# A change to a kernel

A Trainium2 kernel in raw Bass. Each change is traced through the code before it is run; then its result is given, and at the end why.

## The inputs

The reference program's inputs, by name, type and shape:

~~~text
x: float32 [2, 128, 256]
ctx_2048: float32 [2, 2048, 256]
mask_BxS2_bk0: bool [2, 2048]
L0_attn_in_proj_w: float32 [256, 1024]
L0_attn_conv_w: float32 [512, 1, 4]
L0_attn_conv_b: float32 [512]
L0_attn_x_proj_w: float32 [512, 160]
L0_attn_dt_proj_w: float32 [128, 512]
L0_attn_dt_proj_b: float32 [512]
L0_attn_out_proj_w: float32 [512, 256]
L0_attn_A_log: float32 [512, 16]
L0_attn_D_param: float32 [512]
L0_ffn_gate_w: float32 [16, 256]
L0_ffn_w13: float32 [16, 352, 256]
L0_ffn_w2: float32 [16, 256, 176]
L0_ffn_sw13: float32 [704, 256]
L0_ffn_sw2: float32 [256, 352]
~~~

## The kernel

This version passes the check below. Parts that the changes do not touch are left out, as marked.

~~~python
from contextlib import ExitStack
import concourse.bass as bass
from concourse import mybir
F32 = mybir.dt.float32
BF16 = mybir.dt.bfloat16
U8 = mybir.dt.uint8
ALU = mybir.AluOpType
ACT = mybir.ActivationFunctionType
AX = mybir.AxisListType
def build(nc, x, ctx_t, ctx_n, mask, in_w, chan, x_w, dt_w, out_w, gate_w, w13, w2, out):
    P = 128
    B, T, D = x.shape
    KEYS = ctx_n.shape[1]
    KD = D // P
    KB = KEYS // 512
    C = out_w.shape[0]
    CT = C // P
    R = dt_w.shape[0]
    N = (x_w.shape[1] - R) // 2
    TAPS = 4
    E = gate_w.shape[1]
    PAIRS = w13.shape[0]
    I = w13.shape[3] // 2
    TOPK = 6
    HC = [(0, P), (P, P), (2 * P, 2 * I - 2 * P)]
    SCALE = float(D) ** -0.5
    LN_EPS, RMS_EPS = 1e-5, 1e-6
    MASKED = -1e30
    NBC = 2 * N * T // 512
    with ExitStack() as ctx:
# ... lines 31 to 34 left out
        def sem(name):
            return ctx.enter_context(nc.semaphore(name))
        work = psum("work", [P, 4, 512])
        tr_ps = psum("tr_ps", [P, 512])
        xt_ps = psum("xt_ps", [P, 512])
        tok_ps = psum("tok_ps", [P, 512])
        acc_ps = psum("acc_ps", [P, 512])
# ... lines 42 to 47 stand in the diff
        ctx_len = KD * KEYS
        def ctxT_sb(b):
            return big[:, 2 * b * ctx_len:(2 * b + 1) * ctx_len].rearrange("p (c k) -> p c k", c=KD)
        def ctxN_sb(b):
            return big[:, (2 * b + 1) * ctx_len:(2 * b + 2) * ctx_len].rearrange("p (c d) -> p c d", d=D)
        def w13_sb(p):
            n = KD * 4 * I
            return big[:, p * n:(p + 1) * n].rearrange("p (c e i) -> p c e i", c=KD, e=2)
        def w2_off(p):
            return w13_len + (PAIRS - 1 - p) * 3 * D
        def w2_sb(p):
            return big[:, w2_off(p):w2_off(p) + 3 * D].rearrange("p (c d) -> p c d", c=3)
        inw_sb = sb("inw_sb", [P, KD, 2 * C])
        xw_sb = sb("xw_sb", [P, CT, R + 2 * N])
        dtw_sb = sb("dtw_sb", [P, C])
# ... lines 63 to 66 left out
        half_sb = sb("half_sb", [P, CT, TAPS + 1])
        negA_sb = sb("negA_sb", [P, CT, N])
        ones_bf = sb("ones_bf", [1, P], BF16)
        ident = sb("ident", [P, P])
        ident_bf = sb("ident_bf", [P, P], BF16)
        pick = sb("pick", [3 * 2 * N, 2 * N], BF16)
# ... lines 73 to 83 left out
        xT_sb = sb("xT_sb", [P, B, KD, T])
        probs = sb("probs", [P, 2, KEYS])
        p_sb = probs[:, 0, :]
        pT_sb = probs[:, 1, :].rearrange("p (c t) -> p c t", t=T)
        bc0 = sb("bc0", [P, 2 * N * T])
        bc_sb = [bc0[:, :], probs[:, :, :].rearrange("p a k -> p (a k)")]
        mx4 = sb("mx4", [P, B, KB])
# ... lines 91 to 97 left out
        hpad = sb("hpad", [P, CT, T + TAPS - 1])
        cg = sb("cg", [P, CT, T])
        th = sb("th", [P, CT, T])
        thg = sb("thg", [P, CT, T])
        z_sb = sb("z_sb", [P, CT, T])
        u_sb = sb("u_sb", [P, B, CT, T])
# ... lines 104 to 108 left out
        rr = sb("rr", [P, B, 3])
        dtn = sb("dtn", [P, R])
        dtT = sb("dtT", [P, T])
        bcn = sb("bcn", [P, 2, N])
        bcr = sb("bcr", [P, 2, N])
        parts = sb("parts", [P, 3, 2, N], BF16)
        partsT = sb("partsT", [3 * 2 * N, T], BF16)
        dA = sb("dA", [P, 2, N, T])
        st = sb("st", [P, 2, N, T])
        mask_u8 = st[0:1, 0].rearrange("p n t -> p (n t)")[:, 0:B * KEYS // 4].bitcast(U8)
        y_sb = sb("y_sb", [P, T])
# ... lines 120 to 124 left out
        mask_sb = ffn_buf[0:1, 0:B * KEYS // 2].bitcast(BF16)
# ... lines 126 to 136 left out
        cw = sb("cw", [P, B, E + 2])
        ld_x, ld_mask, ld_inw, ld_chan = sem("ld_x"), sem("ld_mask"), sem("ld_inw"), sem("ld_chan")
# ... lines 139 to 156 stand in the diff
                tke_ready tkr_ready cw_ready cw_const sentinel
                gu_ready tg_ready t1_ready hf_ready tr_ready hT_ready w2_done fin_ready""".split():
            s[name] = sem(name)
        bn_done = [sem(f"bn_done{l}") for l in range(3)]
        var_ready = [sem(f"var_ready{l}") for l in range(3)]
        ve_ready = [sem(f"ve_ready{l}") for l in range(3)]
        rstd_ready = [sem(f"rstd_ready{l}") for l in range(3)]
# ... lines 164 to 169 stand in the diff
            def load_ctx(b):
                src = ctx_t[b].rearrange("(c p) k -> p c k", p=P)
                for j in range(KB):
                    sp.dma_start(ctxT_sb(b)[:, :, j * 512:(j + 1) * 512],
                                 src[:, :, j * 512:(j + 1) * 512]).then_inc(ld_ctxT[b][j], 16)
                nat = ctx_n[b].rearrange("(c p) d -> p c d", p=P)
                half = KEYS // P // 2
                for j in range(2):
                    sp.dma_start(ctxN_sb(b)[:, j * half:(j + 1) * half, :],
                                 nat[:, j * half:(j + 1) * half, :]).then_inc(ld_ctxN[b][j], 16)
            sp.dma_start(x_sb[:, :, :], x.rearrange("b t d -> t b d")).then_inc(ld_x, 16)
            sp.dma_start(mask_u8[:, :], mask).then_inc(ld_mask, 16)
            load_ctx(0)
            sp.dma_start(inw_sb[:, :, :], in_w.rearrange("(c p) n -> p c n", p=P)).then_inc(ld_inw, 16)
            sp.dma_start(chan_sb[:, :, :], chan).then_inc(ld_chan, 16)
            sp.dma_start(xw_sb[:, :, :], x_w.rearrange("(c p) n -> p c n", p=P)).then_inc(ld_xw, 16)
            sp.dma_start(dtw_sb[:, :], dt_w).then_inc(ld_dtw, 16)
            load_ctx(1)
# ... lines 188 to 199 stand in the diff
            early2 = [p for p in range(PAIRS) if w2_off(p) >= 4 * ctx_len]
            for p in early:
# ... lines 202 to 204 left out
            sp.wait_ge(s["readout_ready"], 2)
            for p in range(PAIRS):
# ... lines 207 to 215 left out
        def _(pool):
# ... lines 217 to 223 left out
            def rsqrt_var(l, b):
                pool.wait_ge(var_ready[l], b + 1)
                g.tensor_scalar(ve[:, b, l:l + 1], mv[:, b, l, 1:2], LN_EPS, None, ALU.add).then_inc(ve_ready[l], 1)
                pool.wait_ge(ve_ready[l], b + 1)
                g.tensor_tensor(rstd[:, b, l:l + 1], ve[:, b, l:l + 1], neghalf[:, 0:1],
                                ALU.pow).then_inc(rstd_ready[l], 1)
            def rsqrt_rms(b):
                pool.wait_ge(s["ss_ready"], 3 * (b + 1))
                g.tensor_scalar(sse[:, b, :], ss[:, b, :], RMS_EPS, None, ALU.add).then_inc(s["sse_ready"], 1)
                pool.wait_ge(s["sse_ready"], b + 1)
                g.tensor_tensor(rr[:, b, :], sse[:, b, :], neghalf[:, :], ALU.pow).then_inc(s["rr_ready"], 1)
# ... lines 235 to 244 stand in the diff
            rsqrt_var(0, 0)
# ... lines 246 to 260 stand in the diff
            a = nc.scalar
            def xT_copy(l, b):
                act.wait_ge(xT_psum[l], b + 1)
                a.copy(xT_sb[:, b].rearrange("p c t -> p (c t)"), xt_ps[:, 0:D]).then_inc(xT_ready[l], 1)
            def softmax_exp(b):
                act.wait_ge(s["nm_ready"], b + 1)
                for j in range(KB):
                    a.activation(p_sb[:, j * 512:(j + 1) * 512], work[:, j, :], ACT.Exp, bias=nm[:, b:b + 1],
                                 scale=SCALE, accum_out=sum4[:, b, j:j + 1]).then_inc(s["probs_ready"], 1)
# ... lines 270 to 307 stand in the diff
                    act.wait_ge(s["dt_ready"], b + 1)
                if k >= 2:
                    act.wait_ge(s["scan_done"], k - 1)
                for n in range(N):
                    last = a.activation(dA[:, k % 2, n, 1:T], dt_sb[:, b, i, 1:T], ACT.Exp,
                                        scale=negA_sb[:, i, n:n + 1])
                last.then_inc(s["dA_ready"], 1)
            def gate_exp(b):
                act.wait_ge(s["nlg_ready"], b + 1)
                a.activation(ex[:, :], lg_ps, ACT.Exp, bias=nlg[:, b:b + 1],
                             accum_out=exs[:, :]).then_inc(s["ex_ready"], 1)
            def ffn_tanh(b, p):
                for e in range(2):
                    k = 2 * (PAIRS * b + p) + e
# ... lines 322 to 324 left out
                    a.activation(tg[:, k % 4, :], work[:, k % 4, 0:I], ACT.Tanh, scale=0.5).then_inc(s["tg_ready"], 1)
            def hT_copy(b, p):
                k = PAIRS * b + p
                act.wait_ge(s["tr_ready"], k + 1)
                if k >= 2:
                    act.wait_ge(s["w2_done"], k - 1)
                a.copy(hT[:, k % 2, 0:2 * P], tr_ps[:, 0:2 * P]).then_inc(s["hT_ready"], 1)
# ... lines 332 to 366 stand in the diff
            decays(1, 1)
            ffn_tanh(0, 0)
            for p in range(1, PAIRS):
# ... lines 370 to 373 left out
            hT_copy(0, PAIRS - 1)
            xT_copy(2, 1)
# ... lines 376 to 380 left out
            hT_copy(1, PAIRS - 1)
        @block.vector
        def _(dve):
# ... lines 384 to 388 left out
            def ln_apply(l, b, src):
                if l:
                    dve.wait_ge(xT_psum[l - 1], b + 1)
# ... lines 392 to 401 stand in the diff
                v.tensor_scalar(nm[:, b:b + 1], mx[:, b:b + 1], -SCALE, None, ALU.mult).then_inc(s["nm_ready"], 1)
                v.tensor_scalar(valid[:, b:b + 1], mx[:, b:b + 1], 0.1 * MASKED, None,
                                ALU.is_gt).then_inc(s["valid_ready"], 1)
            def pT_copy(b, j):
                dve.wait_ge(s["pT_psum"], KB * b + j + 1)
                v.tensor_copy(probs[:, 1, j * 512:(j + 1) * 512], work[:, j, :]).then_inc(s["pT_dve"], 1)
            def attn_sums(b):
                dve.wait_ge(s["probs_ready"], KB * (b + 1))
                v.reduce_sum(rsum[:, b:b + 1], sum4[:, b, :], AX.X).then_inc(s["sum_done"], 1)
# ... lines 411 to 414 left out
                v.tensor_tensor(rvalid[:, b:b + 1], rinv[:, b:b + 1], valid[:, b:b + 1],
                                ALU.mult).then_inc(s["rvalid_ready"], 1)
            def residual1(b):
                dve.wait_ge(s["readout_ready"], b + 1)
                dve.wait_ge(s["rvalid_ready"], b + 1)
                v.scalar_tensor_tensor(out=x1_sb[:, b, :], in0=ro_ps, scalar=rvalid[:, b:b + 1],
                                       in1=x_sb[:, b, :], op0=ALU.mult, op1=ALU.add).then_inc(s["x1_ready"], 1)
                dve.wait_ge(s["x1_ready"], b + 1)
                ln_stats(1, b, x1_sb[:, b, :])
# ... lines 424 to 452 stand in the diff
                v.tensor_copy(parts[:, 0], bcn[:, :, :]).then_inc(s["part0"], 1)
                dve.wait_ge(s["part0"], b + 1)
                v.tensor_tensor(bcr[:, :, :], bcn[:, :, :], parts[:, 0], ALU.subtract).then_inc(s["rest1"], 1)
                dve.wait_ge(s["rest1"], b + 1)
                v.tensor_copy(parts[:, 1], bcr[:, :, :]).then_inc(s["part1"], 1)
                dve.wait_ge(s["part1"], b + 1)
# ... lines 459 to 479 stand in the diff
                dve.wait_ge(s["q_ready"], b + 1)
                dve.wait_ge(s["ln_ready"], b + 1)
                v.tensor_tensor(dt_sb[:, b], z_sb[:, :, :], th[:, :, :], ALU.add).then_inc(s["dt_ready"], 1)
                dve.wait_ge(s["dt_ready"], b + 1)
                v.tensor_tensor(dtu_sb[:, b], dt_sb[:, b], u_sb[:, b], ALU.mult).then_inc(s["dtu_ready"], 1)
            def scan(b, i):
                k = CT * b + i
                cm = bc_sb[b][:, N * T:2 * N * T]
                flat = st[:, k % 2].rearrange("p n t -> p (n t)")
                dve.wait_ge(s["dA_ready"], k + 1)
                dve.wait_ge(s["dBu_ready"], k + 1)
                v.tensor_tensor_scan(flat, dA[:, k % 2].rearrange("p n t -> p (n t)"), flat, 0.0,
# ... lines 492 to 508 stand in the diff
            def residual2(b):
                dve.wait_ge(s["op_ready"], b + 1)
                v.tensor_tensor(x2_sb[:, b, :], op_ps, x1_sb[:, b, :], ALU.add).then_inc(s["x2_ready"], 1)
# ... lines 512 to 514 left out
            def route(b):
                dve.wait_ge(s["lg_ready"], b + 1)
                v.tensor_reduce(nlg[:, b:b + 1], lg_ps, AX.X, ALU.max, negate=True).then_inc(s["nlg_ready"], 1)
# ... lines 518 to 539 left out
            def ffn_h(b, p):
                if p == 0:
                    dve.wait_ge(s["cw_ready"], b + 1)
                k0 = 2 * (PAIRS * b + p)
                for k in (k0, k0 + 1):
                    dve.wait_ge(s["tg_ready"], k + 1)
                    v.scalar_tensor_tensor(out=tg[:, k % 4, :], in0=tg[:, k % 4, :], scalar=1.0,
                                           in1=work[:, k % 4, 0:I], op0=ALU.add, op1=ALU.mult)\
                        .then_inc(s["t1_ready"], 1)
                if k0 >= 4:
                    dve.wait_ge(s["tr_ready"], k0 // 2 - 1)
                for k in (k0, k0 + 1):
                    e = k - k0
                    dve.wait_ge(s["t1_ready"], k + 1)
                    v.scalar_tensor_tensor(out=h_sb[:, (k0 // 2) % 2, e * I:(e + 1) * I], in0=tg[:, k % 4, :],
                                           scalar=cw[:, b, 2 * p + e:2 * p + e + 1],
                                           in1=work[:, k % 4, I:2 * I], op0=ALU.mult, op1=ALU.mult)\
                        .then_inc(s["hf_ready"], 1)
            def finish(b):
                dve.wait_ge(s["w2_done"], PAIRS * (b + 1))
                v.tensor_tensor(fin_sb[:, b, :], acc_ps[:, b * D:(b + 1) * D], x2_sb[:, b, :],
                                ALU.add).then_inc(s["fin_ready"], 1)
            v.memset(ones_bf[:, :], 1.0).then_inc(s["ones_ready"], 1)
            v.memset(hpad[:, :, 0:TAPS - 1], 0.0).then_inc(s["pads_ready"], 1)
# ... lines 564 to 570 left out
            ln_stats(0, 1, x_sb[:, 1, :])
# ... lines 572 to 579 stand in the diff
            v.tensor_tensor(tmp_pick[:, :], ident[0:3 * Q, 0:Q], ident[0:3 * Q, Q:2 * Q],
                            ALU.add).then_inc(s["pick_half"], 1)
# ... lines 582 to 588 stand in the diff
            dve.wait_ge(ld_chan, 16)
            v.tensor_scalar(half_sb[:, :, :], chan_sb[:, :, 0:TAPS + 1], 0.5, None, ALU.mult)\
                .then_inc(s["half_ready"], 1)
# ... lines 592 to 629 stand in the diff
            residual2(1)
            finish(0)
            route(1)
            for p in range(PAIRS):
                ffn_h(1, p)
            finish(1)
        @block.tensor
        def _(pe):
            t_ = nc.tensor
            def xT(l, b):
                pe.wait_ge(xn_ready[l], b + 1)
                if l == 0 and b == 0:
                    pe.wait_ge(s["ident_ready"], 1)
# ... lines 643 to 720 stand in the diff
                pe.wait_ge(ld_outw, 16)
                for i in range(CT):
                    last = t_.matmul(op_ps, sg_sb[:, b, i, :], outw_sb[:, i, :], start=(i == 0), stop=(i == CT - 1))
                last.then_inc(s["op_ready"], 1)
            def router(b):
                xT(2, b)
                pe.wait_ge(xT_ready[2], b + 1)
                pe.wait_ge(ld_gw, 16)
# ... lines 729 to 747 stand in the diff
                    pe.wait_ge(s["hT_ready"], 2 * k)
# ... lines 749 to 756 stand in the diff
                    last = t_.matmul(acc_ps[:, b * D:(b + 1) * D], hT[0:m, k % 2, c * P:(c + 1) * P],
# ... lines 758 to 780 stand in the diff
    import concourse.bacc as bacc
    from concourse.bass_utils import run_bass_kernel_spmd as run
    a = {k: np.asarray(v) for k, v in inputs.items()}
    C = a["L0_attn_out_proj_w"].shape[0]
# ... lines 785 to 788 left out
    E, I2, D = a["L0_ffn_w13"].shape
    I = I2 // 2
    sw13 = a["L0_ffn_sw13"].reshape(2, 2, I, D).transpose(1, 0, 2, 3).reshape(2, I2, D)
    w13 = np.concatenate([a["L0_ffn_w13"], sw13], axis=0).reshape(-1, 2, I2, D).transpose(0, 3, 1, 2)
# ... lines 793 to 807 left out
~~~

## The check

Each version is built for the chip and then run in the instruction-level simulator with its race detector on. The run must end, and the outputs must be finite and agree with the reference within bounds. A version can fail by a data race, a semaphore race, a deadlock, NaN or inf, wrong values, a read of memory that it has not written, or a refusal by the build. The simulator fills memory that was never written with NaN and refuses most reads of bytes that still belong to an earlier tile. The race detector takes semaphore waits and drains, with what follows from them, as order. Queue order serves between TensorE's matmuls and transposes, except in the row-tile case below; on another engine it does not order a compute instruction's write after an earlier compute instruction's read, whatever the distance. It also counts as data races, when nothing orders them, two engines on one PSUM bank and 32-partition quadrant, reads included; two matmuls from different row tiles of one tiling mode into one bank and quadrant; and two Pool instructions in which different Q7 cores both read or both write the same 16 partitions, the cores being counted from each operand's start partition. A wait on an engine's compute instruction covers its earlier compute instructions. Most reads of SBUF or PSUM bytes last written under another tensor's name are refused, padding included.

## Change 1, to the kernel above

~~~diff
--- before.py
+++ after.py
@@ -42,6 +42,13 @@
         ro_ps = tok_ps[:, 0:D]
         op_ps = tok_ps[:, D:2 * D]
         lg_ps = xt_ps[:, 256:256 + E]
+        xp_ps = xt_ps[:, D:D + R + 2 * N]
+        h_ps = acc_ps
+        z_ps = acc_ps
+        gate_ps = tr_ps
+        dtT_ps = tr_ps[:, 0:T]
+        partsT_ps = tr_ps[0:6 * N, T:T + T // 2].bitcast(BF16)
+        bc_ps = [tr_ps, acc_ps]
         w13_len = PAIRS * KD * 4 * I
         w2_len = PAIRS * 3 * D
         big = sb("big", [P, w13_len + w2_len])
@@ -139,18 +146,17 @@
         ld_xw, ld_dtw, ld_outw, ld_gw = sem("ld_xw"), sem("ld_dtw"), sem("ld_outw"), sem("ld_gw")
         ld_ctxT = [[sem(f"ld_ctxT{b}{j}") for j in range(KB)] for b in range(B)]
         ld_ctxN = [[sem(f"ld_ctxN{b}{j}") for j in range(2)] for b in range(B)]
-        ld_w13 = [sem(f"ld_w13_{p}") for p in range(PAIRS)]
-        ld_w2 = [sem(f"ld_w2_{p}") for p in range(PAIRS)]
+        ld_ffn = [sem(f"ld_ffn{p}") for p in range(PAIRS)]
         stored = sem("stored")
         s = {}
         for name in """zeroed ident_ready ident_bf_ready pick_half pick_ready mask_ready ones_ready consts_ready
                 half_ready A_exp A_ready pads_ready dA0_ready
                 scores_ready max4_done max_done nm_ready valid_ready probs_ready pT_psum pT_act pT_dve
                 readout_ready sum_done rinv_done rvalid_ready x1_ready
-                h_ready gate_ready hpad_ready tap_act tap_done tanh_h u_ready tanh_g sg_ready
+                h_ready gate_ready hpad_ready tap0_done tap_done tanh_h u_ready tanh_g sg_ready
                 xp_ready ss_ready sse_ready rr_ready dtn_ready bcn_ready part0 rest1 part1 part2
                 dtT_psum dtT_ready partsT_psum partsT_ready z_psum z_ready abs_ready e_ready w_ready nc_ready
-                ln_ready q_ready dt_ready dtu_ready bc_psum bcB_ready bcC_ready
+                ln_ready q_ready dt_ready dtu_ready bc_psum bc_even bc_odd y_psum
                 dA_ready dBu_ready scan_done mulC_done y_ready y2_ready yg_ready
                 op_ready x2_ready
                 lg_ready nlg_ready ex_ready exr_ready sc_ready v8_ready v8s_ready tks_ready rep_ready chosen_ready
@@ -164,6 +170,16 @@
         xn_ready = [sem(f"xn_ready{l}") for l in range(3)]
         xT_psum = [sem(f"xT_psum{l}") for l in range(3)]
         xT_ready = [sem(f"xT_ready{l}") for l in range(3)]
+        on_pe = [True] * CT + [False] * CT
+        def state_used(eng, k):
+            if on_pe[k]:
+                eng.wait_ge(s["y_psum"], sum(on_pe[:k + 1]))
+            else:
+                eng.wait_ge(s["y_ready"], k + 1 - sum(on_pe[:k + 1]))
+        def bc_copied(eng, b, n):
+            eng.wait_ge(s["bc_even"], NBC // 2 * b + (n + 1) // 2)
+            if n > 1:
+                eng.wait_ge(s["bc_odd"], NBC // 2 * b + n // 2)
         block = ctx.enter_context(nc.Block())
         @block.sync
         def _(sp):
@@ -188,12 +204,12 @@
             sp.dma_start(outw_sb[:, :, :], out_w.rearrange("(c p) n -> p c n", p=P)).then_inc(ld_outw, 16)
             sp.dma_start(gw_sb[:, :, :], gate_w.rearrange("(c p) n -> p c n", p=P)).then_inc(ld_gw, 16)
             def load_w13(p):
-                sp.dma_start(w13_sb(p), w13[p].rearrange("(c k) e i -> k c e i", k=P)).then_inc(ld_w13[p], 16)
+                sp.dma_start(w13_sb(p), w13[p].rearrange("(c k) e i -> k c e i", k=P)).then_inc(ld_ffn[p], 16)
             def load_w2(p):
                 rows = w2[p * 2 * I:(p + 1) * 2 * I, :]
                 sp.dma_start(w2_sb(p)[:, 0:2, :],
-                             rows[0:2 * P, :].rearrange("(c k) d -> k c d", k=P)).then_inc(ld_w2[p], 16)
-                sp.dma_start(w2_sb(p)[0:HC[2][1], 2, :], rows[2 * P:2 * I, :]).then_inc(ld_w2[p], 16)
+                             rows[0:2 * P, :].rearrange("(c k) d -> k c d", k=P)).then_inc(ld_ffn[p], 16)
+                sp.dma_start(w2_sb(p)[0:HC[2][1], 2, :], rows[2 * P:2 * I, :]).then_inc(ld_ffn[p], 16)
             sp.wait_ge(s["readout_ready"], 1)
             n13 = KD * 4 * I
             early = [p for p in range(PAIRS) if (p + 1) * n13 <= 2 * ctx_len]
@@ -235,10 +251,10 @@
             def inputs(b, i):
                 if i == 0:
                     pool.wait_ge(s["dtu_ready"], b + 1)
-                    pool.wait_ge(s["bcB_ready"], NBC // 2 * (b + 1))
+                    bc_copied(pool, b, NBC // 2)
                 k = CT * b + i
                 if k >= 2:
-                    pool.wait_ge(s["y_ready"], k - 1)
+                    state_used(pool, k - 2)
                 bm = bc_sb[b][:, 0:N * T].rearrange("p (n t) -> p n t", n=N)
                 g.tensor_tensor(st[:, k % 2], bm, dtu_sb[:, b, i:i + 1, :].to_broadcast([P, N, T]),
                                 ALU.mult).then_inc(s["dBu_ready"], 1)
@@ -246,15 +262,17 @@
             rsqrt_var(0, 1)
             rsqrt_var(1, 0)
             rsqrt_rms(0)
+            rsqrt_var(1, 1)
             inputs(0, 0)
             inputs(0, 1)
+            rsqrt_rms(1)
             inputs(0, 2)
-            rsqrt_var(1, 1)
             inputs(0, 3)
-            rsqrt_rms(1)
+            inputs(1, 0)
+            inputs(1, 1)
             rsqrt_var(2, 0)
-            for i in range(CT):
-                inputs(1, i)
+            inputs(1, 2)
+            inputs(1, 3)
             rsqrt_var(2, 1)
         @block.scalar
         def _(act):
@@ -270,38 +288,35 @@
             def pT_copy(b, j):
                 act.wait_ge(s["pT_psum"], KB * b + j + 1)
                 a.copy(probs[:, 1, j * 512:(j + 1) * 512], work[:, j, :]).then_inc(s["pT_act"], 1)
-            def front(b):
-                act.wait_ge(s["hpad_ready"], b + 1)
-                act.wait_ge(s["half_ready"], 1)
-                for i in range(CT):
-                    a.activation(cg[:, i, :], hpad[:, i, TAPS - 1:], ACT.Identity,
-                                 scale=half_sb[:, i, TAPS - 1:TAPS],
-                                 bias=half_sb[:, i, TAPS:TAPS + 1]).then_inc(s["tap_act"], 1)
+            def gate_tanh(b):
+                if b:
+                    act.wait_ge(s["dt_ready"], b)
                 act.wait_ge(s["gate_ready"], b + 1)
-                a.activation(thg[:, :, :].rearrange("p c t -> p (c t)"), work[:, 1, :], ACT.Tanh,
+                a.activation(thg[:, :, :].rearrange("p c t -> p (c t)"), gate_ps[:, :], ACT.Tanh,
                              scale=0.5).then_inc(s["tanh_g"], 1)
+            def conv_tanh(b):
                 act.wait_ge(s["tap_done"], (TAPS - 1) * CT * (b + 1))
                 a.activation(th[:, :, :], cg[:, :, :], ACT.Tanh).then_inc(s["tanh_h"], 1)
             def squares(b):
                 act.wait_ge(s["xp_ready"], b + 1)
                 for k, (lo, n) in enumerate([(0, R), (R, N), (R + N, N)]):
-                    a.activation(z_sb[:, 0, 0:n], work[:, 2, lo:lo + n], ACT.Square, scale=float(n) ** -0.5,
+                    a.activation(z_sb[:, k, 0:n], xp_ps[:, lo:lo + n], ACT.Square, scale=float(n) ** -0.5,
                                  accum_out=ss[:, b, k:k + 1]).then_inc(s["ss_ready"], 1)
-                    act.wait_ge(s["ss_ready"], 3 * b + k + 1)
             def dt_side(b):
                 act.wait_ge(s["dtT_psum"], b + 1)
-                a.copy(dtT[:, :], work[:, 2, 256:256 + T]).then_inc(s["dtT_ready"], 1)
-            def softplus(b):
+                a.copy(dtT[:, :], dtT_ps).then_inc(s["dtT_ready"], 1)
+            def softplus_exp(b):
                 act.wait_ge(s["z_ready"], b + 1)
                 a.activation(th[:, :, :], z_sb[:, :, :], ACT.Abs).then_inc(s["abs_ready"], 1)
                 act.wait_ge(s["abs_ready"], b + 1)
                 a.activation(thg[:, :, :], th[:, :, :], ACT.Exp, scale=-1.0).then_inc(s["e_ready"], 1)
+            def softplus_ln(b):
                 act.wait_ge(s["w_ready"], b + 1)
                 a.activation(th[:, :, :], cg[:, :, :], ACT.Ln).then_inc(s["ln_ready"], 1)
-            def c_copy(b, j):
-                act.wait_ge(s["bc_psum"], NBC * b + NBC // 2 + j + 1)
-                lo = (NBC // 2 + j) * 512
-                a.copy(bc_sb[b][:, lo:lo + 512], work[:, j, :]).then_inc(s["bcC_ready"], 1)
+            def bc_copy(b, j):
+                act.wait_ge(s["bc_psum"], NBC * b + j + 1)
+                a.copy(bc_sb[b][:, j * 512:(j + 1) * 512], bc_ps[j % 2][:, :])\
+                    .then_inc(s["bc_odd" if j % 2 else "bc_even"], 1)
             def decays(b, i):
                 k = CT * b + i
                 if i == 0:
@@ -332,35 +347,40 @@
                 m = HC[2][1]
                 a.copy(hT[0:m, k % 2, 2 * P:3 * P], tr_ps[0:m, 2 * P:3 * P]).then_inc(s["hT_ready"], 1)
             xT_copy(0, 0)
+            xT_copy(0, 1)
             softmax_exp(0)
             pT_copy(0, 0)
             pT_copy(0, 2)
             act.wait_ge(ld_chan, 16)
             a.activation(negA_sb[:, :, :], chan_sb[:, :, TAPS + 3:NCH], ACT.Exp).then_inc(s["A_exp"], 1)
             xT_copy(1, 0)
-            front(0)
+            gate_tanh(0)
+            conv_tanh(0)
+            softmax_exp(1)
             squares(0)
             dt_side(0)
-            softplus(0)
+            softplus_exp(0)
+            pT_copy(1, 0)
+            pT_copy(1, 2)
+            softplus_ln(0)
+            for j in (1, 3, 5):
+                bc_copy(0, j)
+            bc_copy(0, 7)
             act.wait_ge(s["A_ready"], 1)
             act.wait_ge(s["dA0_ready"], 2)
             decays(0, 0)
-            for j in range(4):
-                c_copy(0, j)
-            xT_copy(0, 1)
+            xT_copy(1, 1)
+            gate_tanh(1)
             decays(0, 1)
-            softmax_exp(1)
-            pT_copy(1, 0)
-            pT_copy(1, 2)
-            xT_copy(1, 1)
-            front(1)
+            conv_tanh(1)
             squares(1)
+            dt_side(1)
             decays(0, 2)
-            dt_side(1)
-            softplus(1)
+            softplus_exp(1)
+            softplus_ln(1)
+            for j in range(NBC):
+                bc_copy(1, j)
             decays(0, 3)
-            for j in range(4):
-                c_copy(1, j)
             decays(1, 0)
             xT_copy(2, 0)
             gate_exp(0)
@@ -392,10 +412,10 @@
                 dve.wait_ge(rstd_ready[l], b + 1)
                 v.tensor_scalar(xn_sb[:, b, :], src, mv[:, b, l, 0:1], rstd[:, b, l:l + 1],
                                 ALU.subtract, ALU.mult).then_inc(xn_ready[l], 1)
-            def score_max(b):
-                for j in range(KB):
-                    dve.wait_ge(s["scores_ready"], KB * b + j + 1)
-                    v.reduce_max(mx4[:, b, j:j + 1], work[:, j, :], AX.X).then_inc(s["max4_done"], 1)
+            def bank_max(b, j):
+                dve.wait_ge(s["scores_ready"], KB * b + j + 1)
+                v.reduce_max(mx4[:, b, j:j + 1], work[:, j, :], AX.X).then_inc(s["max4_done"], 1)
+            def row_max(b):
                 dve.wait_ge(s["max4_done"], KB * (b + 1))
                 v.reduce_max(mx[:, b:b + 1], mx4[:, b, :], AX.X).then_inc(s["max_done"], 1)
                 dve.wait_ge(s["max_done"], b + 1)
@@ -424,29 +444,33 @@
                 ln_apply(1, b, x1_sb[:, b, :])
             def conv(b):
                 dve.wait_ge(s["h_ready"], b + 1)
-                v.tensor_copy(hpad[:, :, TAPS - 1:], work[:, 0, :].rearrange("p (c t) -> p c t", c=CT))\
+                v.tensor_copy(hpad[:, :, TAPS - 1:], h_ps[:, :].rearrange("p (c t) -> p c t", c=CT))\
                     .then_inc(s["hpad_ready"], 1)
                 dve.wait_ge(s["hpad_ready"], b + 1)
-                dve.wait_ge(s["tap_act"], CT * (b + 1))
+                for i in range(CT):
+                    v.tensor_scalar(cg[:, i, :], hpad[:, i, TAPS - 1:], half_sb[:, i, TAPS - 1:TAPS],
+                                    half_sb[:, i, TAPS:TAPS + 1], ALU.mult, ALU.add).then_inc(s["tap0_done"], 1)
                 for k in range(TAPS - 1):
                     for i in range(CT):
                         if k:
                             dve.wait_ge(s["tap_done"], CT * ((TAPS - 1) * b + k - 1) + i + 1)
+                        else:
+                            dve.wait_ge(s["tap0_done"], CT * b + i + 1)
                         v.scalar_tensor_tensor(out=cg[:, i, :], in0=hpad[:, i, k:k + T],
                                                scalar=half_sb[:, i, k:k + 1], in1=cg[:, i, :],
                                                op0=ALU.mult, op1=ALU.add).then_inc(s["tap_done"], 1)
                 dve.wait_ge(s["tanh_g"], b + 1)
                 v.scalar_tensor_tensor(out=sg_sb[:, b].rearrange("p c t -> p (c t)"),
                                        in0=thg[:, :, :].rearrange("p c t -> p (c t)"), scalar=1.0,
-                                       in1=work[:, 1, :], op0=ALU.add, op1=ALU.mult).then_inc(s["sg_ready"], 1)
+                                       in1=gate_ps[:, :], op0=ALU.add, op1=ALU.mult).then_inc(s["sg_ready"], 1)
                 dve.wait_ge(s["tanh_h"], b + 1)
                 v.scalar_tensor_tensor(out=u_sb[:, b], in0=th[:, :, :], scalar=1.0, in1=cg[:, :, :],
                                        op0=ALU.add, op1=ALU.mult).then_inc(s["u_ready"], 1)
             def normed(b):
                 dve.wait_ge(s["rr_ready"], b + 1)
-                v.tensor_scalar(dtn[:, :], work[:, 2, 0:R], rr[:, b, 0:1], None, ALU.mult)\
+                v.tensor_scalar(dtn[:, :], xp_ps[:, 0:R], rr[:, b, 0:1], None, ALU.mult)\
                     .then_inc(s["dtn_ready"], 1)
-                v.tensor_tensor(bcn[:, :, :], work[:, 2, R:R + 2 * N].rearrange("p (a n) -> p a n", a=2),
+                v.tensor_tensor(bcn[:, :, :], xp_ps[:, R:R + 2 * N].rearrange("p (a n) -> p a n", a=2),
                                 rr[:, b, 1:3].unsqueeze(2).to_broadcast([P, 2, N]),
                                 ALU.mult).then_inc(s["bcn_ready"], 1)
                 dve.wait_ge(s["bcn_ready"], b + 1)
@@ -459,21 +483,23 @@
                 v.tensor_tensor(parts[:, 2], bcr[:, :, :], parts[:, 1], ALU.subtract).then_inc(s["part2"], 1)
             def partsT_copy(b):
                 dve.wait_ge(s["partsT_psum"], b + 1)
-                v.tensor_copy(partsT[:, :], tr_ps[0:6 * N, 0:T // 2].bitcast(BF16)).then_inc(s["partsT_ready"], 1)
+                v.tensor_copy(partsT[:, :], partsT_ps).then_inc(s["partsT_ready"], 1)
             def dt_bias(b):
                 dve.wait_ge(s["z_psum"], b + 1)
-                v.tensor_tensor(z_sb[:, :, :], work[:, 3, :].rearrange("p (c t) -> p c t", c=CT),
+                v.tensor_tensor(z_sb[:, :, :], z_ps[:, :].rearrange("p (c t) -> p c t", c=CT),
                                 chan_sb[:, :, TAPS + 1:TAPS + 2].to_broadcast([P, CT, T]),
                                 ALU.add).then_inc(s["z_ready"], 1)
-            def b_copy(b, j):
+            def bc_copy(b, j):
                 dve.wait_ge(s["bc_psum"], NBC * b + j + 1)
-                v.tensor_copy(bc_sb[b][:, j * 512:(j + 1) * 512], work[:, j, :]).then_inc(s["bcB_ready"], 1)
-            def softplus(b):
+                v.tensor_copy(bc_sb[b][:, j * 512:(j + 1) * 512], bc_ps[j % 2][:, :])\
+                    .then_inc(s["bc_odd" if j % 2 else "bc_even"], 1)
+            def softplus_w(b):
                 dve.wait_ge(s["e_ready"], b + 1)
                 v.tensor_scalar(cg[:, :, :], thg[:, :, :], 1.0, None, ALU.add).then_inc(s["w_ready"], 1)
                 dve.wait_ge(s["w_ready"], b + 1)
                 v.scalar_tensor_tensor(out=thg[:, :, :], in0=cg[:, :, :], scalar=-1.0, in1=thg[:, :, :],
                                        op0=ALU.add, op1=ALU.subtract).then_inc(s["nc_ready"], 1)
+            def softplus_sum(b):
                 dve.wait_ge(s["nc_ready"], b + 1)
                 v.scalar_tensor_tensor(out=z_sb[:, :, :], in0=z_sb[:, :, :], scalar=0.0, in1=thg[:, :, :],
                                        op0=ALU.max, op1=ALU.subtract).then_inc(s["q_ready"], 1)
@@ -492,17 +518,21 @@
                                      ALU.mult, ALU.add).then_inc(s["scan_done"], 1)
                 dve.wait_ge(s["scan_done"], k + 1)
                 if i == 0:
-                    dve.wait_ge(s["bcC_ready"], NBC // 2 * (b + 1))
+                    bc_copied(dve, b, NBC)
                 v.tensor_tensor(flat, flat, cm, ALU.mult).then_inc(s["mulC_done"], 1)
-                dve.wait_ge(s["mulC_done"], k + 1)
-                if k:
+                if not on_pe[k]:
+                    dve.wait_ge(s["mulC_done"], k + 1)
                     dve.wait_ge(s["y2_ready"], k)
-                v.reduce_sum(y_sb[:, :], st[:, k % 2].rearrange("p n t -> p t n"), AX.X).then_inc(s["y_ready"], 1)
-                dve.wait_ge(s["y_ready"], k + 1)
+                    v.reduce_sum(y_sb[:, :], st[:, k % 2].rearrange("p n t -> p t n"), AX.X)\
+                        .then_inc(s["y_ready"], 1)
+            def gated(b, i):
+                k = CT * b + i
+                state_used(dve, k)
                 if k:
                     dve.wait_ge(s["yg_ready"], k)
                 v.scalar_tensor_tensor(out=y2_sb[:, :], in0=u_sb[:, b, i], scalar=chan_sb[:, i, TAPS + 2:TAPS + 3],
-                                       in1=y_sb[:, :], op0=ALU.mult, op1=ALU.add).then_inc(s["y2_ready"], 1)
+                                       in1=work[:, i, 0:T] if on_pe[k] else y_sb[:, :],
+                                       op0=ALU.mult, op1=ALU.add).then_inc(s["y2_ready"], 1)
                 dve.wait_ge(s["y2_ready"], k + 1)
                 v.scalar_tensor_tensor(out=sg_sb[:, b, i], in0=y2_sb[:, :], scalar=0.5, in1=sg_sb[:, b, i],
                                        op0=ALU.mult, op1=ALU.mult).then_inc(s["yg_ready"], 1)
@@ -572,8 +602,9 @@
             ln_apply(0, 0, x_sb[:, 0, :])
             ln_apply(0, 1, x_sb[:, 1, :])
             dve.wait_ge(ld_mask, 16)
-            v.tensor_scalar(mask_sb[:, :], mask_u8[:, :], 1.0, -MASKED, ALU.subtract, ALU.mult)\
-                .then_inc(s["mask_ready"], 1)
+            for b in range(B):
+                v.tensor_scalar(mask_sb[:, b * KEYS:(b + 1) * KEYS], mask_u8[:, b * KEYS:(b + 1) * KEYS],
+                                1.0, -MASKED, ALU.subtract, ALU.mult).then_inc(s["mask_ready"], 1)
             dve.wait_ge(s["ident_ready"], 1)
             v.tensor_copy(ident_bf[:, :], ident[:, :]).then_inc(s["ident_bf_ready"], 1)
             Q = 2 * N
@@ -582,7 +613,9 @@
             dve.wait_ge(s["pick_half"], 1)
             v.tensor_tensor(pick[:, :], tmp_pick[:, :], ident[0:3 * Q, 2 * Q:3 * Q],
                             ALU.add).then_inc(s["pick_ready"], 1)
-            score_max(0)
+            for j in range(KB):
+                bank_max(0, j)
+            row_max(0)
             pT_copy(0, 1)
             pT_copy(0, 3)
             attn_sums(0)
@@ -592,38 +625,49 @@
             dve.wait_ge(s["A_exp"], 1)
             v.tensor_scalar(negA_sb[:, :, :], negA_sb[:, :, :], -1.0, None, ALU.mult).then_inc(s["A_ready"], 1)
             residual1(0)
+            bank_max(1, 0)
+            bank_max(1, 1)
             dve.wait_ge(s["half_ready"], 1)
             dve.wait_ge(s["pads_ready"], 1)
             conv(0)
+            bank_max(1, 2)
+            bank_max(1, 3)
+            row_max(1)
             normed(0)
             partsT_copy(0)
             dt_bias(0)
-            for j in range(4):
-                b_copy(0, j)
-            softplus(0)
-            scan(0, 0)
-            score_max(1)
-            scan(0, 1)
             pT_copy(1, 1)
+            bc_copy(0, 0)
+            softplus_w(0)
+            bc_copy(0, 2)
+            softplus_sum(0)
+            bc_copy(0, 4)
+            bc_copy(0, 6)
             pT_copy(1, 3)
             attn_sums(1)
             residual1(1)
+            scan(0, 0)
             conv(1)
+            gated(0, 0)
             normed(1)
             partsT_copy(1)
+            scan(0, 1)
+            dt_bias(1)
+            softplus_w(1)
+            softplus_sum(1)
+            gated(0, 1)
             scan(0, 2)
-            dt_bias(1)
-            for j in range(4):
-                b_copy(1, j)
-            softplus(1)
+            gated(0, 2)
             scan(0, 3)
+            gated(0, 3)
             residual2(0)
             dve.wait_ge(s["sentinel"], 2)
             dve.wait_ge(s["cw_const"], 1)
             route(0)
             for i in range(CT):
+                ffn_h(0, 2 * i)
                 scan(1, i)
-                ffn_h(0, 2 * i)
+                gated(1, i)
                 ffn_h(0, 2 * i + 1)
             for p in range(2 * CT, PAIRS):
                 ffn_h(0, p)
@@ -643,78 +687,97 @@
                 for c in range(KD):
                     last = t_.transpose(xt_ps[:, c * P:(c + 1) * P], xn_sb[:, b, c * P:(c + 1) * P], ident[:, :])
                 last.then_inc(xT_psum[l], 1)
-            def attention(b):
-                xT(0, b)
-                pe.wait_ge(xT_ready[0], b + 1)
-                pe.wait_ge(s["mask_ready"], 1)
-                pe.wait_ge(s["ones_ready"], 1)
+            def scores(b, j):
+                if j == 0:
+                    pe.wait_ge(xT_ready[0], b + 1)
                 if b:
-                    pe.wait_ge(s["bcC_ready"], NBC // 2 * b)
-                for j in range(KB):
-                    pe.wait_ge(ld_ctxT[b][j], 16)
-                    for c in range(KD):
-                        t_.matmul(work[:, j, :], xT_sb[:, b, c, :], ctxT_sb(b)[:, c, j * 512:(j + 1) * 512],
-                                  start=(c == 0), stop=False)
-                    lo = b * KEYS + j * 512
-                    t_.matmul(work[:, j, :], ones_bf[:, :], mask_sb[:, lo:lo + 512],
-                              start=False, stop=True).then_inc(s["scores_ready"], 1)
-                for j in range(KB):
-                    pe.wait_ge(s["probs_ready"], KB * b + j + 1)
-                    for c in range(4):
-                        lo = j * 512 + c * P
-                        last = t_.transpose(work[:, j, c * P:(c + 1) * P], p_sb[:, lo:lo + P], ident[:, :])
-                    last.then_inc(s["pT_psum"], 1)
-                for j in range(KB):
-                    pe.wait_ge(s["pT_dve" if j % 2 else "pT_act"], KB // 2 * b + j // 2 + 1)
-                    pe.wait_ge(ld_ctxN[b][j // 2], 16)
-                    for c in range(4 * j, 4 * j + 4):
-                        last = t_.matmul(ro_ps, pT_sb[:, c, :], ctxN_sb(b)[:, c, :],
-                                         start=(c == 0), stop=(c == 4 * KB - 1))
-                last.then_inc(s["readout_ready"], 1)
-            def front(b):
+                    pe.wait_ge(s["pT_dve" if j % 2 else "pT_act"], KB // 2 * (b - 1) + j // 2 + 1)
+                pe.wait_ge(ld_ctxT[b][j], 16)
+                for c in range(KD):
+                    t_.matmul(work[:, j, :], xT_sb[:, b, c, :], ctxT_sb(b)[:, c, j * 512:(j + 1) * 512],
+                              start=(c == 0), stop=False)
+                if j == 0:
+                    pe.wait_ge(s["mask_ready"], b + 1)
+                    pe.wait_ge(s["ones_ready"], 1)
+                lo = b * KEYS + j * 512
+                t_.matmul(work[:, j, :], ones_bf[:, :], mask_sb[:, lo:lo + 512],
+                          start=False, stop=True).then_inc(s["scores_ready"], 1)
+            def transposes(b, j):
+                pe.wait_ge(s["probs_ready"], KB * b + j + 1)
+                for c in range(4):
+                    lo = j * 512 + c * P
+                    last = t_.transpose(work[:, j, c * P:(c + 1) * P], p_sb[:, lo:lo + P], ident[:, :])
+                last.then_inc(s["pT_psum"], 1)
+            def readout(b, c0, n):
+                if c0 == 0 and b:
+                    pe.wait_ge(s["x1_ready"], b)
+                for c in range(c0, c0 + n):
+                    j = c // 4
+                    if c % 4 == 0:
+                        pe.wait_ge(s["pT_dve" if j % 2 else "pT_act"], KB // 2 * b + j // 2 + 1)
+                        pe.wait_ge(ld_ctxN[b][j // 2], 16)
+                    last = t_.matmul(ro_ps, pT_sb[:, c, :], ctxN_sb(b)[:, c, :],
+                                     start=(c == 0), stop=(c == 4 * KB - 1))
+                if c0 + n == 4 * KB:
+                    last.then_inc(s["readout_ready"], 1)
+            def in_proj(b):
                 xT(1, b)
                 pe.wait_ge(xT_ready[1], b + 1)
                 pe.wait_ge(ld_inw, 16)
-                for half, ready in ((0, "h_ready"), (1, "gate_ready")):
+                if b:
+                    bc_copied(pe, b - 1, NBC)
+                for half, dst, ready in ((0, h_ps, "h_ready"), (1, gate_ps, "gate_ready")):
                     for i in range(CT):
                         for c in range(KD):
                             lo = half * C + i * P
-                            last = t_.matmul(work[:, half, i * T:(i + 1) * T], inw_sb[:, c, lo:lo + P],
+                            last = t_.matmul(dst[:, i * T:(i + 1) * T], inw_sb[:, c, lo:lo + P],
                                              xT_sb[:, b, c, :], start=(c == 0), stop=(c == KD - 1))
                     last.then_inc(s[ready], 1)
+            def x_proj(b):
+                if not b:
+                    pe.wait_ge(xT_ready[0], B)
                 pe.wait_ge(s["u_ready"], b + 1)
                 pe.wait_ge(ld_xw, 16)
                 for i in range(CT):
-                    last = t_.matmul(work[:, 2, 0:R + 2 * N], u_sb[:, b, i, :], xw_sb[:, i, :],
-                                     start=(i == 0), stop=(i == CT - 1))
+                    last = t_.matmul(xp_ps, u_sb[:, b, i, :], xw_sb[:, i, :], start=(i == 0), stop=(i == CT - 1))
                 last.then_inc(s["xp_ready"], 1)
+            def turn(b):
                 pe.wait_ge(s["dtn_ready"], b + 1)
-                pe.wait_ge(s["bcn_ready"], b + 1)
-                t_.transpose(work[:, 2, 256:256 + T], dtn[:, :], ident[:, :]).then_inc(s["dtT_psum"], 1)
+                pe.wait_ge(s["sg_ready"], b + 1)
+                t_.transpose(dtT_ps, dtn[:, :], ident[:, :]).then_inc(s["dtT_psum"], 1)
                 pe.wait_ge(s["part2"], b + 1)
                 pe.wait_ge(s["ident_bf_ready"], 1)
-                t_.transpose(tr_ps[0:6 * N, 0:T // 2].bitcast(BF16), parts[:, :, :, :].rearrange("p a b n -> p (a b n)"),
+                pe.wait_ge(s["dtT_ready"], b + 1)
+                t_.transpose(partsT_ps, parts[:, :, :, :].rearrange("p a b n -> p (a b n)"),
                              ident_bf[:, :]).then_inc(s["partsT_psum"], 1)
+            def dt_proj(b):
                 pe.wait_ge(s["dtT_ready"], b + 1)
                 pe.wait_ge(ld_dtw, 16)
                 for i in range(CT):
-                    last = t_.matmul(work[:, 3, i * T:(i + 1) * T], dtw_sb[:, i * P:(i + 1) * P], dtT[:, :],
+                    last = t_.matmul(z_ps[:, i * T:(i + 1) * T], dtw_sb[:, i * P:(i + 1) * P], dtT[:, :],
                                      start=True, stop=True)
                 last.then_inc(s["z_psum"], 1)
-                pe.wait_ge(s["partsT_ready"], b + 1)
-                pe.wait_ge(s["pick_ready"], 1)
-                pe.wait_ge(s["sg_ready"], b + 1)
-                for j in range(NBC):
-                    if j == 3:
-                        pe.wait_ge(s["z_ready"], b + 1)
-                    if j >= 4:
-                        pe.wait_ge(s["bcB_ready"], NBC // 2 * b + j - 3)
-                    for q in range(4):
-                        n = 4 * j + q
-                        last = t_.matmul(work[:, j % 4, q * T:(q + 1) * T],
-                                         pick[:, n:n + 1].to_broadcast([3 * 2 * N, P]), partsT[:, :],
-                                         start=True, stop=True)
-                    last.then_inc(s["bc_psum"], 1)
+            def spread(b, j):
+                if j == 0:
+                    pe.wait_ge(s["partsT_ready"], b + 1)
+                    pe.wait_ge(s["pick_ready"], 1)
+                if j == 1:
+                    pe.wait_ge(s["z_ready"], b + 1)
+                if j >= 2:
+                    pe.wait_ge(s["bc_odd" if j % 2 else "bc_even"], NBC // 2 * b + j // 2)
+                for q in range(4):
+                    n = 4 * j + q
+                    last = t_.matmul(bc_ps[j % 2][:, q * T:(q + 1) * T],
+                                     pick[:, n:n + 1].to_broadcast([3 * 2 * N, P]), partsT[:, :],
+                                     start=True, stop=True)
+                last.then_inc(s["bc_psum"], 1)
+            def sum_states(b, i):
+                k = CT * b + i
+                pe.wait_ge(s["mulC_done"], k + 1)
+                for n in range(N):
+                    last = t_.matmul(work[:, i, 0:T], ident[:, :], st[:, k % 2, n, :],
+                                     start=(n == 0), stop=(n == N - 1))
+                last.then_inc(s["y_psum"], 1)
             def out_proj(b):
                 pe.wait_ge(s["yg_ready"], CT * (b + 1))
                 pe.wait_ge(s["x1_ready"], B)
@@ -729,19 +792,19 @@
                 for c in range(KD):
                     last = t_.matmul(lg_ps, xT_sb[:, b, c, :], gw_sb[:, c, :], start=(c == 0), stop=(c == KD - 1))
                 last.then_inc(s["lg_ready"], 1)
-            def gate_up(b, p):
-                pe.wait_ge(ld_w13[p], 16)
-                for e in range(2):
+            def gate_up(b, p, *es):
+                pe.wait_ge(ld_ffn[p], 48)
+                for e in es or range(2):
                     k = 2 * (PAIRS * b + p) + e
                     if k >= 4:
                         pe.wait_ge(s["hf_ready"], k - 3)
                     else:
-                        pe.wait_ge(s["bcC_ready"], NBC // 2 * B)
+                        pe.wait_ge(s["yg_ready"], CT)
                     for c in range(KD):
                         last = t_.matmul(work[:, k % 4, 0:2 * I], xT_sb[:, b, c, :], w13_sb(p)[:, c, e, :],
                                          start=(c == 0), stop=(c == KD - 1))
                     last.then_inc(s["gu_ready"], 1)
-            def down(b, p):
+            def turn_h(b, p):
                 k = PAIRS * b + p
                 pe.wait_ge(s["hf_ready"], 2 * k + 2)
                 if k:
@@ -749,8 +812,10 @@
                 for c, (lo, m) in enumerate(HC):
                     last = t_.transpose(tr_ps[0:m, c * P:c * P + T], h_sb[:, k % 2, lo:lo + m], ident[:, :])
                 last.then_inc(s["tr_ready"], 1)
+            def down(b, p):
+                k = PAIRS * b + p
                 pe.wait_ge(s["hT_ready"], 2 * k + 2)
-                pe.wait_ge(ld_w2[p], 32)
+                pe.wait_ge(ld_ffn[p], 48)
                 if p == 0 and b:
                     pe.wait_ge(s["fin_ready"], b)
                 for c, (lo, m) in enumerate(HC):
@@ -758,23 +823,56 @@
                                      w2_sb(p)[0:m, c, :], start=(p == 0 and c == 0),
                                      stop=(p == PAIRS - 1 and c == 2))
                 last.then_inc(s["w2_done"], 1)
-            attention(0)
-            front(0)
-            attention(1)
-            front(1)
+            xT(0, 0)
+            scores(0, 0)
+            xT(0, 1)
+            for j in range(1, KB):
+                scores(0, j)
+            for j in range(KB):
+                transposes(0, j)
+            readout(0, 0, 4 * KB)
+            scores(1, 0)
+            scores(1, 1)
+            in_proj(0)
+            scores(1, 2)
+            scores(1, 3)
+            x_proj(0)
+            turn(0)
+            for j in range(KB):
+                transposes(1, j)
+            dt_proj(0)
+            for j in range(NBC):
+                spread(0, j)
+                readout(1, 2 * j, 2)
+            in_proj(1)
+            sum_states(0, 0)
+            x_proj(1)
+            turn(1)
+            dt_proj(1)
+            sum_states(0, 1)
+            for j in range(NBC):
+                spread(1, j)
+            sum_states(0, 2)
+            sum_states(0, 3)
             out_proj(0)
             router(0)
             gate_up(0, 0)
             for p in range(1, PAIRS):
-                gate_up(0, p)
+                gate_up(0, p, 0)
+                turn_h(0, p - 1)
+                gate_up(0, p, 1)
                 down(0, p - 1)
+            turn_h(0, PAIRS - 1)
             down(0, PAIRS - 1)
             out_proj(1)
             router(1)
             gate_up(1, 0)
             for p in range(1, PAIRS):
-                gate_up(1, p)
+                gate_up(1, p, 0)
+                turn_h(1, p - 1)
+                gate_up(1, p, 1)
                 down(1, p - 1)
+            turn_h(1, PAIRS - 1)
             down(1, PAIRS - 1)
 def kernel(**inputs):
     import numpy as np
~~~

### Trace

**1. Hunks in order.**
- PSUM names: xp_ps in xt_ps; h_ps, z_ps and odd bc_ps on acc_ps; gate_ps, dtT_ps, partsT_ps and even bc_ps on tr_ps.
- Semaphores: ld_ffn merges w13 and w2; tap0_done, bc_even, bc_odd, y_psum are new; tap_act, bcB_ready, bcC_ready go. state_used and bc_copied are helpers.
- Loads: three DMAs per ld_ffn[p].
- Pool: inputs() waits and order.
- ACT: front split; squares use three z_sb slices without inner waits; bc_copy; new order.
- DVE: bank_max/row_max, first tap on DVE, scan/gated split, mask in two pieces, new order.
- PE: attention and front cut up, sum_states added, turn_h split from down, new order.

**2. Sizes.** D=256 fits tok_ps with ro_ps and op_ps. probs is [P,2,KEYS] and doubles as 2·N·T; 6N rows must be at most 128. N=16, KEYS=2048 and CT=KB=4 are consistent with the code, giving NBC=8. xp_ps starts at column 256 of xt_ps, behind the 256 transpose columns.

**3. ld_ffn.** One w13 and two w2 DMAs give 3·16=48. Both gate_up and down wait for 48, the total, so no partial mix can satisfy them.

**4. xt_ps: can a transpose meet a reader of xp_ps?** x_proj(0) follows `xT_ready[1] >= 1` in in_proj(0), so ACT's copy is over. squares(0) on ACT and normed(0) on DVE read the same bank, but normed waits `rr_ready`, which Pool gives after `ss_ready >= 3`. xT(1,1) waits `xn_ready[1] >= 2`, a DVE instruction behind normed(0). xT(2,0) waits on xn_ready[2], behind normed(1). xT(0,1) follows scores(0,0), which waited for the first copy; xT(1,0) follows scores(1,0), which waited `xT_ready[0] >= 2`. The bank is ordered throughout.

**5. tr_ps.** gate is read by ACT, then by DVE after `tanh_g`. turn() writes dtT_ps after `sg_ready`; partsT_ps is written after `dtT_ready`, so ACT's read is over. spread j=0 waits `partsT_ready`. j=2,4,6 wait bc_even >= 4b+1,2,3, and in_proj(1) waits for 4 of each. After spread(1,6), the next writer is turn_h(0,0): hf_ready comes from DVE after tg_ready, and ACT's ffn_tanh stands after every bc_copy(1,j). Ordered.

**6. acc_ps.** h is copied by DVE before dtn, so dt_proj, behind dtT_ready, is after it. spread j=1 waits `z_ready`; j=3,5,7 wait bc_odd 1,2,3. down(0,0) waits hT_ready from ACT, later than bc_copy(1,7).

**7. bc_even with two incrementing engines: semaphore race?** For b=0 DVE adds four; for b=1 ACT adds four. ACT's first needs bc_psum 9, from spread(1,0), which PE reaches only after `bc_copied(pe, 0, 8)` saw even>=4 and odd>=4. The increments are ordered. Pool's `bc_copied(b, 4)` asks even and odd 4b+2: pieces 0 to 3, exactly the B half.

**8. work banks.** scores(1,j) waits for the copy of bank j. sum_states(0,0) writes bank 0 after readout(1) has waited for all pT copies. gated(0,i) reads bank i after `y_psum >= i+1`. gate_up k<4 waits `yg_ready >= 4`, so gated(0,3) is over. For b=1 on_pe is False, and the bank is not touched by sums while the FFN uses it.

**9. st reuse.** inputs(0,2), k=2, calls state_used(0): y_psum>=1. k=5 asks y_psum>=4; k=6 asks `y_ready >= 5-4 = 1`, the reduction for k=4; k=7 asks 2. PE's read follows mulC_done, so DVE is covered too. y_sb is rewritten after `y2_ready >= k`; at k=4 gated(0,3) has supplied 4.

**10. Shared scratch, where DVE or ACT queue order does not protect a read.** cg: tap0 of conv(1) overwrites it; u(0)'s read is covered by z_ready to e_ready, ACT's Ln by ln_ready, and DVE's nc by nc_ready. thg, th and z_sb in batch 1: gate_tanh(1) waits `dt_ready >= 1`, given by the last reader of z_sb and th; thg's readers are earlier. squares write disjoint slices z_sb[:,0..2], so dropping the inner wait leaves no overlap. hpad: h_ready 2 follows PE's wait on bc_even from DVE, after conv(0). dtn, parts, partsT and dtT are each rewritten after a later PE increment (partsT_psum or dtT_psum).

**11. probs.** softmax_exp(1) writes p_sb after nm_ready 2, hence after scores(1,3), which PE issues behind transposes(0) in program order. bc_copy(1,j) needs bc_psum 9 or more, issued after readout(1), so pT_sb is free. TensorE MATMULs complete in program order, as the Trainium skill's TensorE page says.

**12. tok_ps.** readout(1,0,2) waits `x1_ready >= 1`, so residual1(0) has read ro_ps. Its sum is interleaved with spread, but spread's start=True clears bits in tr_ps or acc_ps only; tok_ps keeps its group.

**13. Deadlock, batch 0 with attention 1.** PE: scores(1,0..1), in_proj(0), scores(1,2..3), x_proj(0). DVE: residual1(0), bank_max(1,0..1), conv(0), bank_max(1,2..3), row_max(1), normed(0). ACT: tanhs, softmax_exp(1), squares(0). Each finds its supplier earlier. In the spread loop: j=3 needs bc_odd 1, from ACT after softplus_ln(0), needing w_ready, which DVE gives after bc_copy(0,0). Readout chunk 12, after spread(0,6), needs pT_dve 4, from DVE after bc_copy(0,6), which spread(0,6) has already fed. No cycle.

**14. Deadlock, batch 1.** DVE conv(1) needs ACT conv_tanh(1) past decays(0,1), which has no scan wait. gated(0,0) needs sum_states(0,0), whose only earlier PE need is mulC 1. Pool's rsqrt_rms(1) stands behind inputs(0,1), unblocked. decays(0,2) needs scan_done 1. gated(0,2) needs sum_states(0,2), behind spread(1,7), which ACT's eight copies drain before decays(0,3).

**15. FFN.** gate_up(0,p,0), turn_h(p-1), gate_up(0,p,1): `es=(0,)` is truthy, so only e=0 runs. turn_h(0,0) needs hf 2, from ffn_h(0,0), now ahead of scan(1,0); it needs ffn_tanh(0,0), printed after decays(1,1). The loop body at 370 to 373 is left out, so where decays(1,2) and (1,3) sit is not visible; they need scan_done 5 and 6, after ffn_h(0,0) and ffn_h(0,2). Nothing printed contradicts that.

**16. Operands.** gated takes one PSUM tensor (`work[:, i, 0:T]`) and one SBUF tensor. sum_states uses fp32 ident and st, accumulating with start at n=0. The bitcast partsT_ps holds 128 bf16 in 64 words, an even, aligned run. mask slices b·KEYS with mask_ready 1 and 2 match scores' `b + 1`.

**17. Weighing.** No fault follows from the printed lines. The riskiest access is gate_up's write over the state sums in work, closed by `pe.wait_ge(s["yg_ready"], CT)`. The remaining doubt is the unseen ACT loop against the moved ffn_h, which could only hang. A pass is the forecast.

Verdict before the run: it passes the check (chance of passing: 85 in 100).

### Result

The version passed the check.

## Why change 1 passed

A near version failed with a data race:

~~~text
PsumBankConflict: PSUM bank conflict (core 0): PE WRITE(xt_ps) and the earlier Activation READ(xt_ps) both use PSUM bank 5, partitions 0-31, and nothing orders them: the earlier instruction is Activation instruction #1 and engine PE is only synchronized with Activation instructions through #0.
Prior Instruction I-170 : ACT TensorCopy wait:S[xT_psum0]>=1 out=[dt.float32@xT_sb_set:[[512, 128], [1, 256]]] in=[dt.float32@xt_ps_set:[[512, 128], [1, 256]]]  update:S[xT_ready0]++1
[cut]
~~~

From that version to this one:

~~~diff
--- before.py
+++ after.py
@@ -362,9 +362,9 @@
             softplus_exp(0)
             pT_copy(1, 0)
+            pT_copy(1, 2)
+            softplus_ln(0)
             for j in (1, 3, 5):
                 bc_copy(0, j)
-            softplus_ln(0)
             bc_copy(0, 7)
-            pT_copy(1, 2)
             act.wait_ge(s["A_ready"], 1)
             act.wait_ge(s["dA0_ready"], 2)
@@ -735,4 +735,6 @@
                     last.then_inc(s[ready], 1)
             def x_proj(b):
+                if not b:
+                    pe.wait_ge(xT_ready[0], B)
                 pe.wait_ge(s["u_ready"], b + 1)
                 pe.wait_ge(ld_xw, 16)
@@ -823,6 +825,7 @@
                 last.then_inc(s["w2_done"], 1)
             xT(0, 0)
+            scores(0, 0)
             xT(0, 1)
-            for j in range(KB):
+            for j in range(1, KB):
                 scores(0, j)
             for j in range(KB):
~~~

The place that broke in the near version is `xt_ps` at the start of the PE stream. `xT(0, 0)` and `xT(0, 1)` transpose into the same columns, and ACT's `xT_copy(0, 0)` reads them in between. `xT` itself waits on `xn_ready[l]`, and once on `ident_ready`; the printed part has no wait for that copy.

In this version `scores(0, 0)` stands between the two calls. Its `pe.wait_ge(xT_ready[0], b + 1)` with b = 0 holds PE until the copy is done, and `xT(0, 1)` follows on the same queue.

The near version called `xT(0, 1)` directly after `xT(0, 0)`. Its message names Activation instruction #1, I-170, which waits `S[xT_psum0]>=1` and increments `xT_ready0`: that is `xT_copy(0, 0)`. PE was synchronized only through #0. The PE write is printed without an id, but it can only be `xT(0, 1)`: the call after it, `scores(0, 0)`, waits `xT_ready[0]` for 1, so every later PE write of `xt_ps` is ordered after that copy. The deciding rule is the check's: two engines on one PSUM bank and quadrant need an order. The PSUM page of the Trainium skill describes the same collision on the chip.

The added wait in `x_proj` is not what cures this: it comes later, and `scores(1, 0)` already waits `xT_ready[0]` for 2. Nor is the reordering on ACT, which lies far behind `xT_copy(0, 0)` in that queue.

The trace in hindsight. The forecast was right. Step 4 decided it: "xT(0,1) follows scores(0,0), which waited for the first copy". Step 17 nevertheless ranked the write over the state sums as riskiest.

Step 14 is false in "whose only earlier PE need is mulC 1": `in_proj(1)` stands directly ahead of `sum_states(0, 0)` and needs `xn_ready[1]` at 2, `xT_ready[1]` at 2, `ld_inw`, and `bc_even` and `bc_odd` at 4 each. All are supplied without `gated(0,0)`, so its conclusion stands.

Step 2's N=16 and KEYS=2048 were inferred; they follow from the printed input shapes. Step 15 left the ACT loop open; the pass settles that it does not hang in the simulator.

To carry over. When PE calls that refill one PSUM bank are reordered, find for each refill the wait, in it or earlier on the PE queue, that covers the previous contents' reader; here that wait sits in another helper, so moving the helper moves the protection.
